# A change to a kernel

A Trainium2 kernel in raw Bass. Each change is traced through the code before it is run; then its result is given, and at the end why.

## The inputs

The reference program's inputs, by name, type and shape:

~~~text
x: float32 [625, 1024]
src: int32 [20000]
dst: int32 [20000]
edge_type_2: int32 [20000]
edge_type_8: int32 [20000]
L0_gnn_ln_weight: float32 [1024]
L0_gnn_W_rel: float32 [2, 1024, 286]
L0_gnn_W_root: float32 [1024, 286]
L0_gnn_conv_bias: float32 [286]
L0_gnn_wo_weight: float32 [286, 1024]
L1_gnn_weight: float32 [8, 1024, 1024]
L1_gnn_root: float32 [1024, 1024]
L1_gnn_bias: float32 [1024]
L1_gnn_w_gate: float32 [2048, 1024]
L1_gnn_b_gate: float32 [1024]
~~~

## The kernel

This version passes the check below. Parts that the changes do not touch are left out, as marked.

~~~python
import math
from contextlib import ExitStack
import concourse.bass as bass
from concourse import mybir
ALU = mybir.AluOpType
ACT = mybir.ActivationFunctionType
AX = mybir.AxisListType
F32 = mybir.dt.float32
BF16 = mybir.dt.bfloat16
F16 = mybir.dt.float16
I32 = mybir.dt.int32
RMAX = bass.bass_isa.ReduceOp.max
P = 128
NODES, D = 625, 1024
NT = -(-NODES // P)
NPAD = NT * P
TAIL = NODES - (NT - 1) * P
EVEN = TAIL // 16 * 16
DC = D // P
HALF = D // 2
F = 286
FC = -(-F // P)
FPAD = FC * P
R0, R1 = 2, 8
EDGES = 20000
RUN = 160
EP = EDGES // RUN
# ... lines 28 to 36 left out
PCOLS = PAIR * REL_ALL
# ... lines 38 to 40 left out
BANK_COLS = NT * BANK_NODES * REL_ALL
# ... lines 42 to 49 left out
OH_RING = 3
# ... lines 51 to 62 left out
U_W0, U_WO, U_ROOT, U_REL = 0, 1, 2, 4
F3 = (1 + R0) * F
FH = F3 // 2
# ... lines 66 to 68 left out
FB = HALF // 2
KB = DC // 2
RING_W = 8
STEPS = 8
B11, T2, B21, T1, T3, T4, B12, B22 = range(STEPS)
SEVEN = U_GU - U_REL
def weight_blocks(i):
    if isinstance(i, int) and i < U_REL:
        return 4 * (i - U_ROOT)
    if isinstance(i, int) and i >= U_GU:
        return 8 + STEPS * SEVEN + 4 * (i - U_GU)
    return 8 + STEPS * (i - U_REL)
def build(nc, x_d, src_d, dst_d, t2_d, t8_d, lnw_d, wrel_d, wroot_d, cb_d, wo_d,
          w1_d, root_d, b1_d, wg_d, bg_d, out_d):
    with ExitStack() as ctx:
# ... lines 84 to 92 left out
        xT = sb("xT", [P, 2, DC, NPAD], F16)
        stage = sb("stage", [P, 2, DC * HALF], F32)
        wsplit = sb("wsplit", [P, RING_W, 2, KB * FB], F16)
# ... lines 96 to 211 left out
        psP = ps("psP", [P, NT, 512], F32)
# ... lines 213 to 274 left out
        whi_ready = sem("whi_ready")
        wlo_ready = sem("wlo_ready")
        tdiff_ready = sem("tdiff_ready")
# ... lines 278 to 283 left out
        prod = sem("prod")
        p1_ready = sem("p1_ready")
        p16_ready = sem("p16_ready")
        p167_ready = sem("p167_ready")
# ... lines 288 to 290 left out
        p_lo = sem("p_lo")
# ... lines 292 to 318 left out
        root_full = sem("root_full")
        p_hi = sem("p_hi")
        root_done = sem("root_done")
# ... lines 322 to 348 left out
        def stage_of(i, slot):
            return root_stage if isinstance(i, int) and i == U_ROOT else stage[:, slot, :]
        def raw_block(i, slot, k, f):
            v = stage_of(i, slot).rearrange("p (c f) -> p c f", c=DC)
            return v[:, k * KB:(k + 1) * KB, f * FB:(f + 1) * FB]
        def split_block(s, a):
            return wsplit[:, s, a, :].rearrange("p (c f) -> p c f", c=KB)
        def t_block(n):
            return t_tmp[n].rearrange("p (c f) -> p c f", c=KB)
        RAW = [(0, 0), (0, 1), (1, 0), (1, 1)]
# ... lines 359 to 368 stand in the diff
            k0 = sum(sum(v) for v in BESIDE[:t]) + sum(BESIDE[t][:n])
            return [(k, k % 2) for k in range(k0, k0 + BESIDE[t][n])]
        def counted(t):
            return 2 * -(-P * (t + 1) // (BATCH * PAIR)) + 4
        def agg0_bank(n):
            return psA[:, n, :] if n < 2 else psP[:, 2 + n % 3, :]
# ... lines 375 to 378 left out
        REL = U_REL
# ... lines 380 to 393 left out
        def w0_load(engine, a, n, v):
            part = slice(W0_PARTS[a][0], W0_PARTS[a][1])
            engine.dma_start(unit_weights(U_W0)[0][:, part, n * F:(n + 1) * F],
                             by_chunk(v)[:, part, :]).then_inc(w0_loaded[a], 16)
# ... lines 398 to 401 left out
        def _(sp):
# ... lines 403 to 416 left out
            def load(i, slot, src):
                if not (isinstance(i, int) and i - 2 < U_REL):
                    sp.wait_ge(wlo_ready, weight_blocks(i - 1))
                sp.dma_start(stage[:, slot, :].rearrange("p (c f) -> p c f", c=DC), src).then_inc(stage_full[slot], 16)
            def turn_x(t):
                for a, ready in ((0, x_hi), (1, x_lo)):
                    sp.wait_ge(ready, t)
                    sp.dma_start_transpose(xT[:, a, :, t * P:(t + 1) * P], x_rows[:, a, :]).then_inc(xT_ready[t], 16)
# ... lines 425 to 443 left out
            for t in range(NT):
                sp.wait_ge(x1_ready, t + 1)
                sp.dma_start(x1_home[:, t, :], x[:, t, :]).then_inc(x1_kept, 16)
                if t == 0:
                    sp.wait_ge(wlo_ready, 4)
                for a, ready in ((0, x1_hi), (1, x1_lo)):
                    sp.wait_ge(ready, t + 1)
                    sp.dma_start_transpose(xT[:, a, :, t * P:(t + 1) * P], x1_rows[:, t, a, :]).then_inc(x1T_ready[t], 16)
            sp.wait_ge(wlo_ready, weight_blocks(U_REL))
# ... lines 453 to 458 left out
            sp.wait_ge(p_lo, 5 * 2 * R1)
# ... lines 460 to 462 left out
            def turn_u(t):
                for a, ready in ((0, us_hi), (1, us_lo)):
                    sp.wait_ge(ready, t + 1)
# ... lines 466 to 468 left out
            sp.wait_ge(prod, STEPS * SEVEN)
            sp.wait_ge(wlo_ready, weight_blocks(U_GU))
# ... lines 471 to 501 left out
        def _(act):
# ... lines 503 to 523 left out
            def spread_keys(n, types, bank, gathered):
                act.wait_ge(keys_gathered, gathered)
                nc.scalar.activation(key_spread[:, :, types],
                                     psP[:, bank, 0:NWIN].unsqueeze(2).broadcast_to([P, NWIN, n]),
                                     ACT.Copy).then_inc(keys_spread, 1)
            def split_hi():
                for g in range(2):
                    act.wait_ge(turned, g + 1)
                    nc.scalar.activation(xT[:, 0, 4 * g:4 * g + 4, 0:P],
# ... lines 533 to 542 left out
            def weight_sum(i, slot, loads, parts=range(4)):
                act.wait_ge(stage_full[slot], loads)
                st = stage_of(i, slot)
                for n in parts:
                    part = slice(n * KB * FB, (n + 1) * KB * FB)
                    if isinstance(i, int) and i < U_REL:
                        act.wait_ge(w_used, 1 + slot)
                        land = sp_mem[:, (8 * slot + n) * KB * FB:(8 * slot + n + 1) * KB * FB]
                    else:
                        act.wait_ge(wsum_ready, 4 * (i - U_ROOT) + n + 1)
                        land = p_land
                        if not (isinstance(i, int) and i < U_REL + 2):
                            land = dump[:, :]
                    nc.scalar.activation(land, st[:, part], ACT.Abs,
                                         accum_out=am[:, slot, n:n + 1]).then_inc(wsum_ready, 1)
            def raw_high(i, slot):
                act.wait_ge(scale_step, 4 * i + 4)
                for n, (k, f) in enumerate(RAW):
                    b = weight_blocks(i) + n
                    if i >= U_GU:
                        act.wait_ge(prod, STEPS * (SEVEN - 1) + b % RING_W + 1)
                    nc.scalar.activation(split_block(b % RING_W, 0), raw_block(i, slot, k, f), ACT.Copy,
                                         scale=sc_f[:, scale_col(i, slot), 2:3]).then_inc(whi_ready, 1)
            def step_high(j, slot, n, first=False):
# ... lines 567 to 573 stand in the diff
                                     scale=sc_f[:, scale_col(REL, slot), 2:3]).then_inc(whi_ready, 1)
            def copy_bank(m, bank, copied):
                src = psP[:, bank, 0:BANK_COLS].rearrange("p (s n r) -> p r s n", s=NT, n=BANK_NODES)
                nc.scalar.activation(cnt[:, :, :, bass.ts(m, BANK_NODES)], src, ACT.Copy).then_inc(copied, 1)
            def copy_batch(k, b):
                for i in range(2):
                    act.wait_ge(win_counted, 2 * k + (i + 1 + 4))
# ... lines 581 to 677 left out
            weight_sum(U_REL, 0, slot_load(U_REL))
            act.wait_ge(x1_kept, 16 * NT)
            for n, ready in ((0, 1), (1, 3), (2, 4)):
                act.wait_ge(stot_ready, ready)
                nc.scalar.activation(s_mem[:, n, 0, :, :], s_tot[n], ACT.Copy).then_inc(s_hi, 1)
            act.wait_ge(scale_step, 4 * U_REL + 4)
            for n in range(4):
                step_high(0, 0, n, first=True)
            weight_sum(U_REL + 1, 1, slot_load(U_REL + 1))
            act.wait_ge(stot_ready, 4)
            act.wait_ge(root_full, 2 * NT)
            nc.scalar.activation(xT[:, 0, 0:KB, 2 * P:4 * P], s_tot[3], ACT.Copy).then_inc(s_hi, 1)
            for n in range(4, STEPS):
                step_high(0, 0, n, first=True)
            act.wait_ge(rcnt_ready, 1)
            def bank(n):
                return psP[:, n, :].rearrange("p (t f) -> p t f", t=2)
            def rel_step(j, slot, loads, settled=True, sums_first=False):
                hi = p_part[slot][0]
                def high(dst, src, gain=1.0):
                    nc.scalar.activation(dst, src, ACT.Copy, scale=gain).then_inc(p_hi, 1)
# ... lines 699 to 731 stand in the diff
            rel_step(1, 1, slot_load(U_REL + 3), settled=False)
            rel_step(2, 0, slot_load(U_REL + 4))
            with act.Fori(0, R1 - 2) as k:
                for s in range(2):
                    rel_step(3 + 2 * k + s, 1 - s, slot_load(U_REL + 5 + s) + 16 * k)
            rel_step(2 * R1 - 1, 1, slot_load(U_GU - 1))
            def gate_first(h):
                j = 2 * R1 + h
                act.wait_ge(prod, STEPS * j + 1)
                act.wait_ge(gate_f_ready, h + 1)
                if h == 0:
                    act.wait_ge(agg_full, NT * (2 * R1 - 1))
                else:
                    act.wait_ge(agg_full, NT * 2 * R1)
                nc.scalar.activation(zx[h][:, 2:4, 0:FB], bank(0), ACT.Copy,
# ... lines 747 to 753 stand in the diff
            act.wait_ge(row_scaled, 1)
            def u_high(t):
                nc.scalar.activation(us[:, 0, t, :], u[:, t, :], ACT.Copy, scale=rows_f[:, 1, 2, t:t + 1]).then_inc(us_hi, 1)
            def u_tanh(t):
                act.wait_ge(us_lo, t + 1)
                nc.scalar.activation(u[:, t, :], u[:, t, :], ACT.Tanh).then_inc(tanh_ready, 1)
# ... lines 760 to 779 left out
        def _(pe):
            pe.wait_ge(ident_ready, P // QUAD)
            def gather(out, *parts):
# ... lines 783 to 785 left out
                for n, (f, w) in enumerate(terms):
                    last = nc.tensor.matmul(out, f, w, start=(n == 0), stop=(n == len(terms) - 1))
                return last
            def turn_first():
                pe.wait_ge(xs_ready, 1)
                for g in range(2):
                    for c in range(4):
                        last = nc.tensor.transpose(psA[:, g, c * P:(c + 1) * P], xs[:, (4 * g + c) * P:(4 * g + c + 1) * P],
                                                   ident[:, :])
                    last.then_inc(turned, 1)
            def count_batch(k, b):
                pe.wait_ge(onehot_ready, k + 1)
                for i in range(2):
                    pe.wait_ge(win_copied, 2 * k + (i + 1))
                    out = psP[:, 2 * b + i, 0:BANK_COLS].rearrange("p (s n r) -> p s (n r)", s=NT, n=BANK_NODES)
                    for j in range(BANK_WINS):
                        jj = i * BANK_WINS + j
                        last = nc.tensor.matmul(out[:, :, j * PCOLS:(j + 1) * PCOLS], oh_lo[k % OH_RING][:, jj, :],
                                                oh_key[k % OH_RING][:, jj, :].rearrange("p (s w) -> p s w", s=NT),
                                                start=(j == 0), stop=False, skip_group_check=True)
                    last.then_inc(win_counted, 1)
            def count_any():
                def quad(bank, q, first):
                    pe.wait_ge(any_ready, q + 1)
                    slot = q % ANY_RING
                    for e in range(ANY):
                        last = nc.tensor.matmul(psP[:, bank, 0:BANK_COLS], ring_lo[:, slot, e, :], ring_key[:, slot, e, :],
                                                start=(first and e == 0), stop=False, skip_group_check=True)
                    last.then_inc(any_used, 1)
# ... lines 815 to 821 left out
            def product(out, lhs, i, t, cols, part=None):
                _, hi, lo = unit_weights(i)
                chunks = FC if i == U_WO else DC
                for c in part or range(chunks):
                    for a, w, first in ((0, hi, c == 0), (0, lo, False), (1, hi, False)):
                        last = nc.tensor.matmul(out, lhs[:, a, c, bass.ts(t, P)], w[:, c, cols],
                                                start=first, stop=(c == chunks - 1 and a == 1))
                return last
            def raw_product(out, lhs, i, t):
                s0 = weight_blocks(i) % RING_W
                out = out.rearrange("p (k f) -> p k f", k=2)
                for c in range(DC):
                    s, cols = s0 + 2 * (c // KB), slice(c % KB * FB, (c % KB + 1) * FB)
                    for a, b, first in ((0, 0, c == 0), (0, 1, False), (1, 0, False)):
                        last = nc.tensor.matmul(out, lhs[:, a, c, bass.ts(t, P)], wsplit[:, s:s + 2, b, cols],
                                                start=first, stop=(c == DC - 1 and a == 1))
                return last
            def raw_quarter(out, lhs, i, t, f):
                s0 = weight_blocks(i) % RING_W + f
                for c in range(DC):
                    for a, b, first in ((0, 0, c == 0), (0, 1, False), (1, 0, False)):
                        last = nc.tensor.matmul(out, lhs[:, a, c, bass.ts(t, P)],
# ... lines 844 to 846 left out
            def blocks_ready(n):
                pe.wait_ge(whi_ready, n)
                pe.wait_ge(wlo_ready, n)
            def first_tile():
                pe.wait_ge(q_done, 3)
                pe.wait_ge(turned_split, 2)
                for c in range(DC):
                    pe.wait_ge(w0_lo, c + 1)
                    for h in range(2):
                        last = product(psA[:, h, 0:FH], xT, U_W0, 0, slice(h * FH, (h + 1) * FH), (c,))
                        if c == DC - 1:
                            last.then_inc(q_full, 1)
# ... lines 859 to 861 left out
            def count_tile(t):
                for n in range(4):
# ... lines 864 to 867 left out
                    for c in range(a * DC // 2, (a + 1) * DC // 2):
                        last = product(psA[:, h, 0:FH], xT, U_W0, t, slice(h * FH, (h + 1) * FH), (c,))
                    if a:
                        last.then_inc(q_full, 1)
# ... lines 872 to 884 left out
            gather(psP[:, 4, 0:NWIN], DST64, KEY8).then_inc(keys_gathered, 1)
            gather(psP[:, 3, 0:NWIN], DST64, KEY2).then_inc(keys_gathered, 1)
            pe.wait_ge(wrong_ready, 2)
            nc.tensor.matmul(psP[0:1, 2, 0:RUN + KT], ones[0:EP, :], wrong, start=True, stop=True).then_inc(wrong_counted, 1)
# ... lines 889 to 900 left out
            def degree(r, counts):
                for t in range(NT):
                    for s in range(NT):
                        last = nc.tensor.matmul(degrees[:, r, t:t + 1], counts[:, s, t * P:(t + 1) * P], ones[:, :],
# ... lines 905 to 916 left out
            def aggregate0(t):
                for r in range(R0):
# ... lines 919 to 921 left out
                    for s in range(NT):
                        for a in range(2):
                            last = nc.tensor.matmul(agg0_bank(n)[:, 0:F], cnt2[:, r, s, t * P:(t + 1) * P],
                                                    q_part[a][:, s, r * F:(r + 1) * F],
                                                    start=(s == 0 and a == 0), stop=(s == NT - 1 and a == 1))
                    last.then_inc(agg0_full, 1)
            def turn_y(t):
# ... lines 929 to 931 left out
                for c in range(FC):
                    last = nc.tensor.transpose(psA[:, t % 2, c * P:(c + 1) * P], acc0[:, t, c * P:(c + 1) * P], ident[:, :])
                last.then_inc(y_turned, 1)
            def wo_product(t):
# ... lines 936 to 942 left out
                for n in range(2 * t, 2 * t + 2):
                    if n >= NT:
                        pe.wait_ge(wo_added, n - NT + 1)
                    product(psP[:, n % NT, :], yT, U_WO, t, slice(n % 2 * HALF, (n % 2 + 1) * HALF)).then_inc(wo_full, 1)
            def root_product(t):
                if t == 0:
                    blocks_ready(4)
                pe.wait_ge(wo_added, NT + t + 1)
                pe.wait_ge(x1T_ready[t], 32)
                raw_product(psP[:, t, :], xT, U_ROOT, t).then_inc(root_full, 1)
# ... lines 953 to 956 left out
            for r in range(R0):
                last = degree(R1 + r, cnt2[:, r, :, :])
            last.then_inc(deg0_full, 1)
# ... lines 960 to 981 left out
            def seven(j):
                first = isinstance(j, int) and j == 0
                second = isinstance(j, int) and j == 1
                gate = isinstance(j, int) and j == 2 * R1 + 1
                def part(n, bank, col, lhs, first, done=False):
                    for tt in range(len(lhs)):
                        for c in range(KB):
                            for a, b in ((0, 0), (0, 1), (1, 0)):
                                last = nc.tensor.matmul(psP[:, bank, (col + tt) * FB:(col + tt + 1) * FB], lhs[tt](a, c),
                                                        split_block(n, b)[:, c, :],
                                                        start=(first and tt == 0 and c == 0 and a == 0 and b == 0),
                                                        stop=False, skip_group_check=True)
                    return last
                def x_tiles(k, *tiles):
                    return [lambda a, c, t=t: xT[:, a, k * KB + c, t * P:(t + 1) * P] for t in tiles]
                def s_tiles(n):
# ... lines 998 to 1051 stand in the diff
                    if not (first and t < 2):
                        pe.wait_ge(agg_done, NT * j + t - 1)
                    for s in range(NT):
                        for a in range(2):
                            last = nc.tensor.matmul(psA[:, (NT * h + t) % 2, :], cnt8[:, r, s, t * P:(t + 1) * P],
                                                    p_part[h][a][:, s, :], start=(s == 0 and a == 0), stop=(s == NT - 1 and a == 1))
                    last.then_inc(agg_full, 1)
            def rel_products(j):
                seven(j)
            blocks_ready(8)
            for t in range(NT):
                pe.wait_ge(root_done, t + 1)
                raw_product(psP[:, t, :], xT, U_ROOT + 1, t).then_inc(root_full, 1)
            seven(0)
            rel_products(1)
            aggregate(0, 0, 0, first=True)
# ... lines 1068 to 1079 left out
            def gate_product(n):
                t, h = GATE[n]
                pe.wait_ge(uT_ready[t], 32)
                if t == 0:
                    blocks_ready(weight_blocks(U_GU + h) + 4)
                if n >= NT:
                    pe.wait_ge(z_done, 1 + gate_turn(n - NT))
                raw_product(psP[:, n % NT, :], uT, U_GU + h, t).then_inc(z_full, 1)
            pe.wait_ge(p167_ready, 2 * R1 + 2)
# ... lines 1089 to 1096 left out
            for f in range(2):
                pe.wait_ge(z_done, 1 + gate_turn(NT - 1 + f))
                raw_quarter(psP[:, (2 * NT - 1 + f) % NT, 0:FB], uT, U_GU + 1, NT - 1, f).then_inc(z_full, 1)
        @block.vector
        def _(dve):
# ... lines 1102 to 1106 left out
            ts, stt, tt = nc.vector.tensor_scalar, nc.vector.scalar_tensor_tensor, nc.vector.tensor_tensor
# ... lines 1108 to 1112 left out
            def row_scales(dst, bits, ready=None, least=EXP_LEAST):
# ... lines 1114 to 1116 left out
                if ready:
                    last().then_inc(ready, 1)
                    dve.wait_ge(ready, 1)
                else:
                    step(last())
            def key_rows(out, nodes):
                v = out.rearrange("p (h n r) -> p h n r", h=NT, n=nodes)
                high = iota_lo[:, 0:NT].unsqueeze(2)
                for types in (slice(0, R1), slice(R1, REL_ALL)):
                    n = types.stop - types.start
                    last = stt(v[:, :, 0, types], high.broadcast_to([P, NT, n]), 8.0,
# ... lines 1128 to 1154 left out
            for k in range(KT + 1):
                last = ts(below[:, k, :], win_row[0:EP, :], firsts[:, k:k + 1], None, ALU.is_gt)
            step(last)
            tt(starts, below[:, 0:KT, :], below[:, 1:KT + 1, :], ALU.subtract).then_inc(starts_ready, 1)
# ... lines 1159 to 1165 left out
            tt(fields[:, KEY8, :], hi_int, edges[:, TYPE8, :], ALU.add).then_inc(fields_ready, 1)
            tt(fields[:, KEY2, :], hi_int, edges[:, TYPE2, :], ALU.add).then_inc(fields_ready, 1)
# ... lines 1168 to 1170 left out
            def order_checks():
                step(ts(tops[:, :], dst[:, STEP:RUN + 1:STEP], 1, None, ALU.bitwise_or))
                tt(wrong[:, 0:RUN], dst[:, 0:RUN], dst[:, 1:RUN + 1], ALU.is_gt).then_inc(wrong_ready, 1)
                tt(wrong[:, RUN:RUN + KT], tops[:, :], dst[:, P - 1:SPAN:STEP], ALU.is_ge).then_inc(wrong_ready, 1)
            def x_low(t):
# ... lines 1176 to 1179 left out
                stt(x_rows[:, 1, :], x[:, t, :], rstd[:, 0, t:t + 1], x_rows[:, 0, :], ALU.mult, ALU.subtract).then_inc(x_lo, 1)
            def split_lo(g):
                dve.wait_ge(turned_hi, g + 1)
                stt(xT[:, 1, 4 * g:4 * g + 4, 0:P], psA[:, g, :].rearrange("p (c n) -> p c n", c=4), X_GAIN,
                    xT[:, 0, 4 * g:4 * g + 4, 0:P], ALU.mult, ALU.subtract).then_inc(turned_split, 1)
            def unit_scale(i, slot, shape_of=None):
# ... lines 1186 to 1188 left out
                if isinstance(i, int) and i <= U_WO:
                    top = ar[:, slot, 0:1]
                else:
                    nc.vector.tensor_reduce(asum[:, slot:slot + 1], ar[:, slot, :], AX.X, ALU.add).then_inc(asum_ready, 1)
# ... lines 1193 to 1198 left out
            def wo_low():
                st, hi, lo = flat_weights(U_WO)
                dve.wait_ge(wo_hi, 1)
                stt(lo, st, sc_f[:, scale_col(U_WO, 1), 2:3], hi, ALU.mult, ALU.subtract).then_inc(wo_lo, 1)
            def raw_low(i, slot, blocks=range(4)):
                for n in blocks:
                    k, f = RAW[n]
                    b = weight_blocks(i) + n
                    dve.wait_ge(whi_ready, b + 1)
                    stt(split_block(b % RING_W, 1), raw_block(i, slot, k, f), sc_f[:, scale_col(i, slot), 2:3],
                        split_block(b % RING_W, 0), ALU.mult, ALU.subtract).then_inc(wlo_ready, 1)
            def step_low(j, slot, n):
                dve.wait_ge(whi_ready, weight_blocks(U_REL + j) + n + 1)
                stt(split_block(n, 1), step_block(REL, slot, n), sc_f[:, scale_col(REL, slot), 2:3],
                    split_block(n, 0), ALU.mult, ALU.subtract).then_inc(wlo_ready, 1)
            def first_diffs(j, slot):
                if not (isinstance(j, int) and j == 0):
                    dve.wait_ge(wlo_ready, weight_blocks(U_REL + j))
                tt(t_block(0), raw_block(REL, slot, 0, 1), raw_block(REL, slot, 0, 0), ALU.subtract).then_inc(tdiff_ready, 1)
                dve.wait_ge(tdiff_ready, 4 * j + 1)
# ... lines 1219 to 1231 stand in the diff
            dve.sem_inc(any_copied, 2)
            dve.sem_inc(q_done, 3)
            low_table = iota_lo[:, :].rearrange("p (a b) -> p a b", b=SUB).unsqueeze(1).broadcast_to([P, BATCH, P // SUB, SUB])
            key_table = win_key[:, :].rearrange("p (a r) -> p a r", r=REL_ALL).unsqueeze(1).broadcast_to(
                [P, BATCH, NT * PAIR, REL_ALL])
            def onehot_batch(k):
# ... lines 1238 to 1241 left out
                tt(oh_lo[k % OH_RING].rearrange("p j (a b) -> p j a b", b=SUB), low_table, low, ALU.is_equal)
                tt(oh_key[k % OH_RING].rearrange("p j (a r) -> p j a r", r=REL_ALL), key_table, key,
                   ALU.is_equal).then_inc(onehot_ready, 1)
            def onehot_any():
                e = slice(0, RUN)
                nc.vector.tensor_copy(any_f[:, :, 0], fields[:, LOW, e]).then_inc(any_keys, 1)
                tt(any_f[:, :, 1], fields[:, DST64, e], fields[:, KEY8, e], ALU.add).then_inc(any_keys, 1)
                tt(any_f[:, :, 2], fields[:, DST64, e], fields[:, KEY2, e], ALU.add).then_inc(any_keys, 1)
# ... lines 1250 to 1257 left out
                with dve.Fori(0, BANKS) as g:
                    base = any_base[0:EP, bass.ts(g, 1)]
                    with dve.Fori(0, RUN // ANY) as p:
# ... lines 1261 to 1263 left out
                        for n in range(ANY):
# ... lines 1265 to 1267 left out
                            for a, types in ((1, slice(0, R1)), (2, slice(R1, REL_ALL))):
                                last = ts(key[:, :, types], table[:, :, types], base, any_f[:, i, a:a + 1],
                                          ALU.add, ALU.is_equal)
                        last.then_inc(any_ready, 1)
            def first_sums(t, h):
# ... lines 1273 to 1276 left out
                stt(q_part[1][:, t, cols], src, PROD_GAIN, q_part[0][:, t, cols], ALU.mult, ALU.subtract).then_inc(q_done, 1)
            st0, hi0, lo0 = unit_weights(U_W0)
            def w0_sum(a, c0, c1):
                part = slice(c0, c1)
                dve.wait_ge(w0_loaded[a], 48)
                nc.vector.tensor_reduce(am0[:, part], st0[:, part, :], AX.X, ALU.add,
# ... lines 1283 to 1295 left out
            nc.vector.tensor_reduce(flag[:, :], psP[0:1, 2, 0:RUN + KT], AX.X, ALU.max).then_inc(flag_ready, 1)
# ... lines 1297 to 1308 left out
            def w0_low(*chunks):
                for c in chunks:
                    dve.wait_ge(w0_hi, c + 1)
                    stt(lo0[:, c, :], st0[:, c, :], w0_scale[:, c:c + 1], hi0[:, c, :], ALU.mult, ALU.subtract).then_inc(w0_lo, 1)
# ... lines 1313 to 1375 left out
            def y_low(t):
                dve.wait_ge(y_hi, t + 1)
                tt(yT[:, 1, :, t * P:(t + 1) * P], psA[:, t % 2, 0:FPAD].rearrange("p (c n) -> p c n", c=FC),
                   yT[:, 0, :, t * P:(t + 1) * P], ALU.subtract).then_inc(y_lo, 1)
# ... lines 1380 to 1400 left out
            def wo_add(t, h):
# ... lines 1402 to 1405 left out
                stt(xv, psP[:, n % NT, :], cy[:, t:t + 1], xv, ALU.mult, ALU.add).then_inc(wo_added, 1)
# ... lines 1407 to 1414 left out
            def x1_low(t):
                dve.wait_ge(x1_ready, t + 1)
                dve.wait_ge(x1_hi, t + 1)
                stt(x1_rows[:, t, 1, :], x[:, t, :], X1_GAIN, x1_rows[:, t, 0, :], ALU.mult, ALU.subtract).then_inc(x1_lo, 1)
# ... lines 1419 to 1436 left out
            def root_out(h, t):
                k = NT * h + t + 1
                dve.wait_ge(root_full, k)
                stt(u[:, t, h * HALF:(h + 1) * HALF], psP[:, t, :], ci[:, 3:4], vec[:, h * HALF:(h + 1) * HALF],
                    ALU.mult, ALU.add).then_inc(root_done, 1)
            def root_factor(h):
                if h:
                    dve.wait_ge(root_done, NT)
                step(ts(ci[:, 3:4], sc_f[:, scale_col(REL, h), 3:4], 1.0 / X1_GAIN, None, ALU.mult))
            def x_block(a, k, b):
                return xT[:, a, k * KB:(k + 1) * KB, 2 * b * P:2 * (b + 1) * P]
            A11, A12, A21, A22 = (0, 0), (1, 0), (0, 1), (1, 1)
            def s_sum(n, plus, other, op):
                step(tt(s_tot[n], x_block(0, *plus), x_block(0, *other), op))
                step(tt(s_tot[n], s_tot[n], x_block(1, *plus), ALU.add))
                tt(s_tot[n], s_tot[n], x_block(1, *other), op).then_inc(stot_ready, 1)
            def agg_coef(j, r, slot):
                if not (isinstance(j, int) and j == 0):
                    dve.wait_ge(agg_done, NT * j)
                ts(coef[:, :], rcnt[:, r, :], sc_f[:, scale_col(REL, slot), 3:4], 1.0 / (X1_GAIN * PROD1_GAIN),
                   ALU.mult, ALU.mult).then_inc(coef_ready, 1)
            def agg_add(j, h, *tiles):
                if tiles[0] == 0:
                    dve.wait_ge(coef_ready, j + 1)
                for t in tiles:
                    uv = u[:, t, h * HALF:(h + 1) * HALF]
                    dve.wait_ge(agg_full, NT * j + t + 1)
                    stt(uv, psA[:, (NT * h + t) % 2, :], coef[:, t:t + 1], uv, ALU.mult, ALU.add).then_inc(agg_done, 1)
            def s_low(n, hi, lo):
                dve.wait_ge(s_hi, n + 1)
                tt(lo, s_tot[n], hi, ALU.subtract).then_inc(s_lo, 1)
            def bank(n):
                return psP[:, n, :].rearrange("p (t f) -> p t f", t=2)
            def rel_step(j, slot, agg=None, sums_first=False):
                hi, lo = p_part[slot]
                left, right, low_rows, high_rows = slice(0, FB), slice(FB, HALF), slice(0, 2), slice(2, 4)
                def rest(n, rows, cols, src, gain=1.0):
                    dve.wait_ge(p_hi, 5 * j + n)
                    stt(lo[:, rows, cols], src, gain, hi[:, rows, cols], ALU.mult, ALU.subtract).then_inc(p_lo, 1)
                if agg:
                    agg_coef(agg[0], agg[1], 1 - slot)
                def sum_16():
                    dve.wait_ge(prod, STEPS * j + 2)
                    dve.wait_ge(p1_ready, j + 1)
                    stt(p16_tmp, bank(1), PROD1_GAIN, p1_tmp, ALU.mult, ALU.add).then_inc(p16_ready, 1)
                def sum_22():
                    dve.wait_ge(prod, STEPS * j + 5)
                    stt(p1_tmp, bank(1), PROD1_GAIN, p1_tmp, ALU.mult, ALU.add).then_inc(p167_ready, 1)
                    dve.wait_ge(p167_ready, j + 1)
                    stt(c22[:, :, :], bank(2), PROD1_GAIN, p1_tmp, ALU.mult, ALU.add).then_inc(c22_ready, 1)
                if sums_first:
                    if j:
                        dve.wait_ge(p_lo, 5 * j)
# ... lines 1490 to 1519 stand in the diff
                if agg:
                    if sums_first:
                        agg_add(agg[0], 1 - slot, 0)
                    rest(4, *short)
# ... lines 1524 to 1538 stand in the diff
            for t in range(4):
                dve.wait_ge(x1T_ready[t], 32)
            s_sum(0, A11, A21, ALU.subtract)
            s_sum(3, A22, A21, ALU.add)
            root_out(0, 1)
            dve.wait_ge(stot_ready, 2)
            step(tt(s_tot[1], s_tot[3], x_block(0, *A11), ALU.subtract))
            tt(s_tot[1], s_tot[1], x_block(1, *A11), ALU.subtract).then_inc(stot_ready, 1)
            root_out(0, 2)
            dve.wait_ge(stot_ready, 3)
            step(tt(s_tot[2], x_block(0, *A12), s_tot[1], ALU.subtract))
            tt(s_tot[2], s_tot[2], x_block(1, *A12), ALU.add).then_inc(stot_ready, 1)
# ... lines 1551 to 1553 left out
            root_out(0, 4)
            unit_scale(U_REL, 0)
            dve.wait_ge(x1_kept, 16 * NT)
            first_diffs(0, 0)
            root_factor(1)
            root_out(1, 0)
            for n in range(2):
# ... lines 1561 to 1571 stand in the diff
            step(ts(rc, psC[:, 0:R1 * NT], 1.0, None, ALU.max))
            nc.vector.reciprocal(rc, rc).then_inc(rcnt_ready, 1)
            dve.wait_ge(rcnt_ready, 1)
            s_low(3, xT[:, 0, 0:KB, 2 * P:4 * P], xT[:, 1, 0:KB, 2 * P:4 * P])
            for n in range(4, STEPS):
                step_low(0, 0, n)
            rel_step(0, 0, sums_first=True)
            rel_step(1, 1, (0, 0), sums_first=True)
# ... lines 1580 to 1584 left out
            def bias_of(h, f):
                return vec[:, h * HALF + f * FB:h * HALF + (f + 1) * FB].unsqueeze(1).broadcast_to([P, 2, FB])
            def gate_factor(h):
                ts(gate_f[:, h:h + 1], sc_f[:, scale_col(REL, h), 3:4], 1.0 / X1_GAIN, None,
                   ALU.mult).then_inc(gate_f_ready, 1)
                dve.wait_ge(gate_f_ready, h + 1)
            def gate_16(h):
                j, f = 2 * R1 + h, gate_f[:, h:h + 1]
                dve.wait_ge(prod, STEPS * j + 2)
                dve.wait_ge(p1_ready, j + 1)
                stt(zx[h][:, 0:2, FB:HALF], bank(1), f, zx[h][:, 2:4, 0:FB], ALU.mult, ALU.add).then_inc(p16_ready, 1)
            def gate_11(h):
                j, f = 2 * R1 + h, gate_f[:, h:h + 1]
                dve.wait_ge(prod, STEPS * j + 3)
                stt(zx[h][:, 0:2, 0:FB], bank(0), f, bias_of(h, 0), ALU.mult, ALU.add)
            def gate_22(h):
                j, f = 2 * R1 + h, gate_f[:, h:h + 1]
                dve.wait_ge(prod, STEPS * j + 5)
                left, right = zx[h][:, 2:4, 0:FB], zx[h][:, 2:4, FB:HALF]
                stt(left, bank(1), f, left, ALU.mult, ALU.add).then_inc(p167_ready, 1)
                dve.wait_ge(p167_ready, j + 1)
                stt(right, bank(2), f, left, ALU.mult, ALU.add).then_inc(c22_ready, 1)
            def gate_21(h):
                j, f = 2 * R1 + h, gate_f[:, h:h + 1]
                left, right = zx[h][:, 2:4, 0:FB], zx[h][:, 2:4, FB:HALF]
                dve.wait_ge(prod, STEPS * j + 6)
                stt(left, bank(3), f, left, ALU.mult, ALU.add).then_inc(c21_ready, 1)
            def gate_12(h):
                j, f = 2 * R1 + h, gate_f[:, h:h + 1]
                left, right = zx[h][:, 2:4, 0:FB], zx[h][:, 2:4, FB:HALF]
                dve.wait_ge(c22_ready, j + 1)
                tt(right, right, bias_of(h, 1), ALU.add)
                dve.wait_ge(c21_ready, j + 1)
                tt(left, left, bias_of(h, 0), ALU.add)
                right = zx[h][:, 0:2, FB:HALF]
                dve.wait_ge(prod, STEPS * (j + 1))
                dve.wait_ge(p16_ready, j + 1)
                stt(right, bank(2), f, right, ALU.mult, ALU.add).then_inc(c12_ready, 1)
                stt(zx[h][:, 4, :], psP[:, 4, :], f, vec[:, h * HALF:(h + 1) * HALF], ALU.mult, ALU.add)
                dve.wait_ge(c12_ready, j + 1)
                tt(right, right, bias_of(h, 1), ALU.add).then_inc(zx_done, 1)
            agg_coef(2 * R1 - 1, R1 - 1, 1)
# ... lines 1627 to 1652 stand in the diff
            for t in range(NT):
                step(nc.vector.tensor_reduce(rowmax[:, 1, t:t + 1], u[:, t, :], AX.X, ALU.max, apply_absolute_value=True))
                if t == 3:
                    gate_16(1)
            row_scales([rows[:, 1, a, :] for a in range(4)], rowmax[:, 1, :].bitcast(I32), row_scaled)
            def u_low(t):
                dve.wait_ge(us_hi, t + 1)
                stt(us[:, 1, t, :], u[:, t, :], rows_f[:, 1, 2, t:t + 1], us[:, 0, t, :], ALU.mult, ALU.subtract).then_inc(us_lo, 1)
# ... lines 1661 to 1670 left out
            step(ts(cz[:, 0, :], rows_f[:, 1, 3, :], sc_f[:, scale_col(REL, 0), 3:4], None, ALU.mult))
            def tanh_less_x(t):
                dve.wait_ge(x1_back[t], 16)
                dve.wait_ge(tanh_ready, t + 1)
                tt(u[:, t, :], u[:, t, :], x[:, t, :], ALU.subtract).then_inc(diff_ready, 1)
# ... lines 1676 to 1679 left out
            step(ts(cz[:, 1, :], rows_f[:, 1, 3, :], sc_f[:, scale_col(REL, 1), 3:4], None, ALU.mult))
# ... lines 1681 to 1684 left out
            def z_end(t, h, f, bank, full, done=None):
                c = slice(0, HALF) if f is None else slice(f * FB, (f + 1) * FB)
                cols = slice(h * HALF + c.start, h * HALF + c.stop)
                dve.wait_ge(z_full, full)
                z = stt(zx[h][:, t, c], psP[:, bank, 0:c.stop - c.start], cz[:, h, t:t + 1], zx[h][:, t, c], ALU.mult, ALU.add)
# ... lines 1690 to 1694 left out
                step(tt(zx[h][:, t, c], zx[h][:, t, c], u[:, t, cols], ALU.mult))
                step(stt(x[:, t, cols], x[:, t, cols], 2.0, zx[h][:, t, c], ALU.mult, ALU.add))
            def z_ahead(t, h):
                cols = slice(h * HALF, (h + 1) * HALF)
                dve.wait_ge(diff_ready, t + 1)
                step(tt(zx[h][:, t, :], zx[h][:, t, :], u[:, t, cols], ALU.mult))
                step(stt(x[:, t, cols], x[:, t, cols], 2.0, zx[h][:, t, :], ALU.mult, ALU.add))
            def z_last(t, h, f, bank, full):
                c = slice(f * FB, (f + 1) * FB)
                cols = slice(h * HALF + c.start, h * HALF + c.stop)
                dve.wait_ge(z_full, full)
                step(stt(zx[h][:, t, c], psP[:, bank, 0:FB], cz[:, h, t:t + 1], u[:, t, cols], ALU.mult, ALU.mult))
                step(tt(x[:, t, cols], x[:, t, cols], zx[h][:, t, c], ALU.add))
# ... lines 1708 to 1735 left out
            for h in range(2):
                xv = x[:, t, h * HALF:(h + 1) * HALF]
                ts(xv, xv, mv[:, 1, t, 0:1], rstd[:, 2, t:t + 1], ALU.subtract, ALU.mult).then_inc(last_ready, 1)
# ... lines 1739 to 1755 left out
~~~

## The check

Each version is built for the chip and then run in the instruction-level simulator with its race detector on. The run must end, and the outputs must be finite and agree with the reference within bounds. A version can fail by a data race, a semaphore race, a deadlock, NaN or inf, wrong values, a read of memory that it has not written, or a refusal by the build. The simulator fills memory that was never written with NaN and refuses most reads of bytes that still belong to an earlier tile. The race detector takes semaphore waits and drains, with what follows from them, as order. Queue order serves between TensorE's matmuls and transposes, except in the row-tile case below; on another engine it does not order a compute instruction's write after an earlier compute instruction's read, whatever the distance. It also counts as data races, when nothing orders them, two engines on one PSUM bank and 32-partition quadrant, reads included; two matmuls from different row tiles of one tiling mode into one bank and quadrant; and two Pool instructions in which different Q7 cores both read or both write the same 16 partitions, the cores being counted from each operand's start partition. A wait on an engine's compute instruction covers its earlier compute instructions. Most reads of SBUF or PSUM bytes last written under another tensor's name are refused, padding included.

## Change 1, to the kernel above

~~~diff
--- before.py
+++ after.py
@@ -359,10 +359,15 @@
         def step_block(i, slot, n):
             if n in (T1, T3):
                 return t_block(0)
-            if n == T2:
+            if n in (T2, T4):
                 return t_block(1)
-            return raw_block(i, slot, *{B11: (0, 0), B12: (0, 1), B21: (1, 0), B22: (1, 1), T4: (1, 0)}[n])
-        TDIFF = {T1: 1, T2: 2, T4: 3, T3: 4}
+            return raw_block(i, slot, *{B11: (0, 0), B12: (0, 1), B21: (1, 0), B22: (1, 1)}[n])
+        TDIFF = {T1: 1, T2: 2, T3: 3, T4: 4}
+        FIRST_ORDER = (B11, T2, B21, T1, T3, T4, B12, B22)
+        ORDER = (T2, T1, T3, T4, B11, B12, B21, B22)
+        FREE = {B11: 7, T2: 2, B21: 8, T1: 4, T3: 5, T4: 6, B12: 7, B22: 8}
+        def split_at(j, n):
+            return (FIRST_ORDER if isinstance(j, int) and j == 0 else ORDER).index(n) + 1
         def scale_col(i, slot):
             return i if i <= U_WO else 2 + slot
         def part_batches(t, n):
@@ -567,7 +572,7 @@
                 if first:
                     act.wait_ge(root_full, NT if n < 4 else 2 * NT)
                 else:
-                    act.wait_ge(prod, STEPS * (j - 1) + n + 1)
+                    act.wait_ge(prod, STEPS * (j - 1) + FREE[n])
                 if n in TDIFF:
                     act.wait_ge(tdiff_ready, 4 * j + TDIFF[n])
                 nc.scalar.activation(split_block(n, 0), step_block(REL, slot, n), ACT.Copy,
@@ -699,33 +704,33 @@
                 act.wait_ge(prod, STEPS * j + 1)
                 nc.scalar.activation(p1_tmp, bank(0), ACT.Copy, scale=PROD1_GAIN).then_inc(p1_ready, 1)
                 act.wait_ge(scale_step, 4 * (j + U_REL + 1) + 4)
-                step_high(j + 1, 1 - slot, 0)
-                step_high(j + 1, 1 - slot, 1)
+                step_high(j + 1, 1 - slot, T2)
                 act.wait_ge(prod, STEPS * j + 3)
                 if settled:
                     act.wait_ge(agg_full, NT * (j - 1))
                 high(hi[:, 0:2, 0:FB], bank(0), PROD1_GAIN)
-                step_high(j + 1, 1 - slot, 2)
-                step_high(j + 1, 1 - slot, 3)
+                step_high(j + 1, 1 - slot, T1)
+                step_high(j + 1, 1 - slot, T3)
                 if sums_first:
                     weight_sum(j + (U_REL + 2), slot, loads, parts=(0, 1))
                 act.wait_ge(c22_ready, j + 1)
                 high(hi[:, 2:4, FB:HALF], c22[:, :, :])
+                step_high(j + 1, 1 - slot, T4)
                 if sums_first:
                     weight_sum(j + (U_REL + 2), slot, loads, parts=(2, 3))
                     act.wait_ge(prod, STEPS * (j + 1))
                     high(hi[:, 4, :], psP[:, 4, :], PROD1_GAIN)
-                step_high(j + 1, 1 - slot, 4)
                 act.wait_ge(c21_ready, j + 1)
                 high(hi[:, 2:4, 0:FB], p1_tmp)
-                step_high(j + 1, 1 - slot, 5)
+                step_high(j + 1, 1 - slot, B11)
+                step_high(j + 1, 1 - slot, B12)
                 if not sums_first:
                     act.wait_ge(prod, STEPS * (j + 1))
                     high(hi[:, 4, :], psP[:, 4, :], PROD1_GAIN)
                 act.wait_ge(c12_ready, j + 1)
                 high(hi[:, 0:2, FB:HALF], p16_tmp)
-                step_high(j + 1, 1 - slot, 6)
-                step_high(j + 1, 1 - slot, 7)
+                step_high(j + 1, 1 - slot, B21)
+                step_high(j + 1, 1 - slot, B22)
                 if not sums_first:
                     weight_sum(j + (U_REL + 2), slot, loads)
             rel_step(0, 0, slot_load(U_REL + 2), settled=False, sums_first=True)
@@ -747,7 +752,7 @@
                                      scale=gate_f[:, h:h + 1]).then_inc(p1_ready, 1)
             gate_first(0)
             act.wait_ge(scale_step, 4 * (U_GX + 1) + 4)
-            for n in range(STEPS):
+            for n in ORDER:
                 step_high(2 * R1 + 1, 1, n)
             weight_sum(U_GU, 0, slot_load(U_GU))
             gate_first(1)
@@ -998,54 +1003,68 @@
                     return [lambda a, c, t=t: s_mem[:, n, a, c, t * P:(t + 1) * P] for t in range(2)]
                 S3, S2, S4 = range(3)
                 Z, X, Y, W, V = range(NT)
-                b0 = weight_blocks(U_REL + j)
+                def ready(n):
+                    blocks_ready(weight_blocks(U_REL + j) + split_at(j, n))
+                def wide(k, n0, n1, start, stop=False):
+                    for c in range(KB):
+                        for a, b in ((0, 0), (0, 1), (1, 0)):
+                            last = nc.tensor.matmul(psP[:, V, :].rearrange("p (k f) -> p k f", k=2),
+                                                    xT[:, a, k * KB + c, (NT - 1) * P:NT * P],
+                                                    wsplit[:, n0:n1 + 1:n1 - n0, b, c * FB:(c + 1) * FB],
+                                                    start=(start and c == 0 and a == 0 and b == 0),
+                                                    stop=False, skip_group_check=True)
+                    return last
                 if first:
                     pe.wait_ge(root_done, NT + 1)
                 elif gate:
                     pe.wait_ge(zx_done, 1)
                 else:
                     pe.wait_ge(p_lo, 5 * (j - 1) + 1)
-                blocks_ready(b0 + 1)
-                part(B11, Z, 0, x_tiles(0, 0, 1), True)
-                if second:
-                    pe.wait_ge(p167_ready, j)
-                    blocks_ready(b0 + 2)
-                    part(T2, X, 0, s_tiles(S2), True)
-                if first:
-                    pe.wait_ge(root_done, 2 * NT)
-                elif not gate:
-                    pe.wait_ge(p_lo, 5 * (j - 1) + (3 if second else 4))
-                part(B11, V, 0, x_tiles(0, 4), True).then_inc(prod, 2 if second else 1)
+                ready(B11)
+                last = part(B11, Z, 0, x_tiles(0, 0, 1), True)
+                if gate:
+                    last = part(B11, V, 0, x_tiles(0, 4), True)
+                last.then_inc(prod, 1)
                 if first:
                     pe.wait_ge(s_lo, 3)
                 else:
                     pe.wait_ge(p167_ready, j)
-                if not second:
-                    blocks_ready(b0 + 2)
-                    part(T2, X, 0, s_tiles(S2), True).then_inc(prod, 1)
-                blocks_ready(b0 + 3)
-                part(B21, V, 0, x_tiles(1, 4), False)
+                ready(T2)
+                part(T2, X, 0, s_tiles(S2), True).then_inc(prod, 1)
+                ready(B21)
+                if gate:
+                    part(B21, V, 0, x_tiles(1, 4), False)
                 pe.wait_ge(p1_ready, j + 1)
                 part(B21, Z, 0, x_tiles(1, 0, 1), False).then_inc(prod, 1)
                 if first:
                     pe.wait_ge(s_lo, 4)
+                    pe.wait_ge(root_done, 2 * NT)
                 else:
                     pe.wait_ge(c12_ready, j)
-                blocks_ready(b0 + 4)
+                ready(T1)
                 part(T1, Y, 0, x_tiles(0, 2, 3), True).then_inc(prod, 1)
-                blocks_ready(b0 + 5)
+                ready(T3)
                 pe.wait_ge(p16_ready, j + 1)
                 part(T3, X, 0, s_tiles(S3), False).then_inc(prod, 1)
-                blocks_ready(b0 + 6)
+                ready(T4)
                 if not first:
                     pe.wait_ge(c21_ready, j)
                 part(T4, W, 0, x_tiles(1, 2, 3), True).then_inc(prod, 1)
-                blocks_ready(b0 + 7)
-                part(B12, V, 1, x_tiles(0, 4), False).then_inc(prod, 1)
-                blocks_ready(b0 + 8)
+                ready(B12)
+                if gate:
+                    part(B12, V, 1, x_tiles(0, 4), False).then_inc(prod, 1)
+                else:
+                    if not first:
+                        pe.wait_ge(p_lo, 5 * (j - 1) + (3 if second else 4))
+                    wide(0, B11, B12, True).then_inc(prod, 1)
+                ready(B22)
                 pe.wait_ge(c22_ready, j + 1)
-                part(B22, Y, 0, s_tiles(S4), False)
-                part(B22, V, 1, x_tiles(1, 4), False).then_inc(prod, 1)
+                last = part(B22, Y, 0, s_tiles(S4), False)
+                if gate:
+                    last = part(B22, V, 1, x_tiles(1, 4), False)
+                else:
+                    last = wide(1, B21, B22, False)
+                last.then_inc(prod, 1)
             def aggregate(j, r, h, first=False):
                 pe.wait_ge(p_lo, 5 * (j + 1))
                 for t in range(NT):
@@ -1219,13 +1238,12 @@
                 tt(t_block(1), raw_block(REL, slot, 1, 1), t_block(0), ALU.subtract).then_inc(tdiff_ready, 1)
             def third_diff(j, slot):
                 dve.wait_ge(tdiff_ready, 4 * j + 2)
-                dve.wait_ge(wlo_ready, weight_blocks(U_REL + j) + B21 + 1)
-                v = raw_block(REL, slot, 1, 0)
-                tt(v, v, t_block(1), ALU.subtract).then_inc(tdiff_ready, 1)
+                dve.wait_ge(wlo_ready, weight_blocks(U_REL + j) + split_at(j, T1))
+                tt(t_block(0), raw_block(REL, slot, 1, 1), raw_block(REL, slot, 0, 1), ALU.subtract).then_inc(tdiff_ready, 1)
             def fourth_diff(j, slot):
                 dve.wait_ge(tdiff_ready, 4 * j + 3)
-                dve.wait_ge(wlo_ready, weight_blocks(U_REL + j) + T1 + 1)
-                tt(t_block(0), raw_block(REL, slot, 1, 1), raw_block(REL, slot, 0, 1), ALU.subtract).then_inc(tdiff_ready, 1)
+                dve.wait_ge(wlo_ready, weight_blocks(U_REL + j) + split_at(j, T2))
+                tt(t_block(1), raw_block(REL, slot, 1, 0), t_block(1), ALU.subtract).then_inc(tdiff_ready, 1)
             dve.sem_inc(win_counted, 4)
             dve.sem_inc(win_copied, 4)
             dve.sem_inc(any_used, ANY_RING)
@@ -1490,30 +1508,28 @@
                     sum_16()
                 unit_scale(j + (U_REL + 1), 1 - slot, REL)
                 first_diffs(j + 1, 1 - slot)
-                step_low(j + 1, 1 - slot, 0)
                 if not sums_first:
                     sum_16()
-                step_low(j + 1, 1 - slot, 1)
+                step_low(j + 1, 1 - slot, T2)
                 rest(1, low_rows, left, bank(0), PROD1_GAIN)
-                step_low(j + 1, 1 - slot, 2)
+                step_low(j + 1, 1 - slot, T1)
+                third_diff(j + 1, 1 - slot)
                 if sums_first:
                     sum_22()
-                third_diff(j + 1, 1 - slot)
-                step_low(j + 1, 1 - slot, 3)
+                step_low(j + 1, 1 - slot, T3)
                 fourth_diff(j + 1, 1 - slot)
                 if not sums_first:
                     sum_22()
                 short = (4, slice(0, HALF), psP[:, 4, :], PROD1_GAIN)
                 rest(2, high_rows, right, c22[:, :, :])
-                if not sums_first:
-                    step_low(j + 1, 1 - slot, 4)
+                step_low(j + 1, 1 - slot, T4)
                 dve.wait_ge(prod, STEPS * j + 6)
                 stt(p1_tmp, bank(3), PROD1_GAIN, p1_tmp, ALU.mult, ALU.add).then_inc(c21_ready, 1)
-                if sums_first:
-                    if not agg:
-                        rest(3, *short)
-                    step_low(j + 1, 1 - slot, 4)
+                if sums_first and not agg:
+                    rest(3, *short)
                 rest(3 if agg else 4, high_rows, left, p1_tmp)
+                step_low(j + 1, 1 - slot, B11)
+                step_low(j + 1, 1 - slot, B12)
                 dve.wait_ge(prod, STEPS * (j + 1))
                 dve.wait_ge(p16_ready, j + 1)
                 stt(p16_tmp, bank(2), PROD1_GAIN, p16_tmp, ALU.mult, ALU.add).then_inc(c12_ready, 1)
@@ -1524,15 +1540,12 @@
                 rest(5, low_rows, right, p16_tmp)
                 if agg and not sums_first:
                     agg_add(agg[0], 1 - slot, 0)
-                step_low(j + 1, 1 - slot, 5)
+                step_low(j + 1, 1 - slot, B21)
                 if agg:
                     agg_add(agg[0], 1 - slot, 1)
-                step_low(j + 1, 1 - slot, 6)
+                step_low(j + 1, 1 - slot, B22)
                 if agg:
-                    agg_add(agg[0], 1 - slot, 2)
-                step_low(j + 1, 1 - slot, 7)
-                if agg:
-                    agg_add(agg[0], 1 - slot, 3, 4)
+                    agg_add(agg[0], 1 - slot, 2, 3, 4)
             dve.wait_ge(bias_loaded, 16)
             root_factor(0)
             root_out(0, 0)
@@ -1561,11 +1574,11 @@
                 step_low(0, 0, n)
             root_out(1, 1)
             step_low(0, 0, 2)
-            third_diff(0, 0)
             root_out(1, 2)
             step_low(0, 0, 3)
             root_out(1, 3)
             root_out(1, 4)
+            third_diff(0, 0)
             fourth_diff(0, 0)
             dve.wait_ge(deg_full, R1)
             rc = rcnt[:, :, :].rearrange("p r t -> p (r t)")
@@ -1627,26 +1640,25 @@
             gate_factor(0)
             unit_scale(U_GX + 1, 1)
             first_diffs(2 * R1 + 1, 1)
-            step_low(2 * R1 + 1, 1, 0)
             gate_16(0)
-            step_low(2 * R1 + 1, 1, 1)
+            step_low(2 * R1 + 1, 1, T2)
             dve.wait_ge(gate_bias_loaded, 16)
             gate_11(0)
-            step_low(2 * R1 + 1, 1, 2)
+            step_low(2 * R1 + 1, 1, T1)
             third_diff(2 * R1 + 1, 1)
-            step_low(2 * R1 + 1, 1, 3)
+            step_low(2 * R1 + 1, 1, T3)
             fourth_diff(2 * R1 + 1, 1)
             gate_22(0)
-            step_low(2 * R1 + 1, 1, 4)
+            step_low(2 * R1 + 1, 1, T4)
             gate_21(0)
+            step_low(2 * R1 + 1, 1, B11)
+            step_low(2 * R1 + 1, 1, B12)
             gate_12(0)
             agg_add(2 * R1 - 1, 1, 0)
-            step_low(2 * R1 + 1, 1, 5)
+            step_low(2 * R1 + 1, 1, B21)
             agg_add(2 * R1 - 1, 1, 1)
-            step_low(2 * R1 + 1, 1, 6)
-            agg_add(2 * R1 - 1, 1, 2)
-            step_low(2 * R1 + 1, 1, 7)
-            agg_add(2 * R1 - 1, 1, 3, 4)
+            step_low(2 * R1 + 1, 1, B22)
+            agg_add(2 * R1 - 1, 1, 2, 3, 4)
             gate_factor(1)
             unit_scale(U_GU, 0)
             dve.wait_ge(agg_done, 2 * R1 * NT)
~~~

### Trace

1. Hunks in the diff's order.
- `step_block`, `TDIFF`: T4 moves to `t_block(1)`. T3 becomes difference 3 and T4 difference 4. New names: `FIRST_ORDER`, `ORDER`, `FREE`, `split_at`.
- `step_high`: the `prod` wait uses `FREE[n]`.
- ACT `rel_step` and the loop after `gate_first(0)`: highs run in the order T2, T1, T3, T4, B11, B12, B21, B22.
- PE `seven`: new `ready(n)`. New `wide` uses bank V = 4 and slots (0, 6) or (2, 7). Waits on `p_lo` and `root_done` move.
- `third_diff`, `fourth_diff`: new sources, `t_block` targets and `wlo_ready` waits.
- DVE `rel_step`: lows in the new order.
- DVE start-up: `third_diff(0, 0)` comes later.
- DVE gate section: the same new order of lows.

2. Numbers. `B11, T2, B21, T1, T3, T4, B12, B22 = range(STEPS)` gives B11=0, T2=1, B21=2, T1=3, T3=4, T4=5, B12=6, B22=7. These remain the slot numbers in `wsplit`. `weight_blocks(U_REL + j)` is 8 + 8j: 8 for j=0, 16 for j=1, 24 for j=2. In `FIRST_ORDER` each position equals the slot number. In `ORDER` it does not: T2 is 1st, T1 2nd, T3 3rd, T4 4th, B11 5th, B12 6th, B21 7th, B22 8th.

3. Are the operands of `wide` legal and do they hold the right blocks? `wsplit[:, n0:n1 + 1:n1 - n0, b, ...]` with (0, 6) is `0:7:6`, slots 0 and 6. With (2, 7) it is `2:8:5`, slots 2 and 7. The right operand is [P, 2, FB] and the output is one 512-column fp32 bank, a split that `raw_product` also forms. `k=0` pairs x chunks 0..KB-1 with B11 and B12; `k=1` pairs the upper chunks with B21 and B22. Columns 0:FB receive B11 and B21, columns FB:HALF receive B12 and B22. The sums are the intended ones.

4. Can `wide` overwrite bank 4 before its old contents are read? For j=0, `pe.wait_ge(root_done, 2 * NT)` stands before T1, hence before `wide`, and covers `root_out(1, 4)`. For j=1, `p_lo` at 3 covers `rest(3, *short)` of step 0 (lows 1, 2, short, 4, 5). For j=2 and later, `p_lo` at 5(j-1)+4 covers `rest(4, *short)`. Only the first matmul of `wide(0, ...)` has `start=True`, and its zero region is bank 4 alone, so no other open group loses its bits. This place holds.

5. Are slots released late enough? Outside the gate, slots 0 and 6 are last read by `wide(0, ...)`, which gives `prod` 7; `FREE` has 7 for both. Slots 2 and 7 are last read at 8, and `FREE` has 8. T2, T1, T3, T4 have 2, 4, 5, 6, equal to their places in the `seven` order. These agree.

6. Start-up, j=0. ACT makes highs n=0..3 with `tdiff_ready` needs of at most 2. DVE lows wait on `whi_ready` 9, 10, 11, 12 and give `wlo_ready` the same values. `third_diff(0, 0)` waits `wlo_ready` 8 + `split_at(0, T1)` = 12, reached by `step_low(0, 0, 3)`, which itself waited for ACT's T1 high. Overwriting `t_block(0)` is therefore ordered after its readers. `fourth_diff(0, 0)` waits `tdiff_ready` 3 and `wlo_ready` 10, then rewrites `t_block(1)` after T2's readers. ACT's T3 and T4 highs find `tdiff_ready` 3 and 4. Lows 4..7 wait for 13..16 in matching order. Start-up finishes.

7. Do the lows and highs still pair up for j=1? `step_low` is printed and no hunk touches it:
`dve.wait_ge(whi_ready, weight_blocks(U_REL + j) + n + 1)`.
It adds the slot number n, not `split_at(j, n)`. The hunk offsets confirm that nothing changed there: offset 5 after the first hunk, plus 14 in `seven`, makes 19, and 1219 becomes 1238.

8. Trip `rel_step(0, 0, ...)`, ACT side. After `p1_ready`, `step_high(1, 1, T2)` waits `prod` 2 and `tdiff_ready` 4+2 = 6, giving `whi_ready` 17. ACT then waits `prod` 3, writes `high` 1, and `step_high(1, 1, T1)` waits `prod` 4 and `tdiff_ready` 5, giving 18. Next, `step_high(1, 1, T3)` waits `prod` 5 and `tdiff_ready` 4+3 = 7.

9. Same trip, DVE side. `first_diffs(1, 1)` brings `tdiff_ready` to 6. `step_low(1, 1, T2)` waits `whi_ready` 16+1+1 = 18. ACT reaches 18 without further help: PE needs only `p1_ready`, `s_lo` 4, `root_done` 10 and `whi_ready` and `wlo_ready` 12 for `prod` 4, all given earlier. So that low runs late but runs, and `wlo_ready` becomes 17. `rest(1, ...)` finds `p_hi` 1. Then `step_low(1, 1, T1)` waits `whi_ready` 16+3+1 = 20.

10. Who can raise `whi_ready` from 18 to 20? Only ACT's T3 and T4 highs for j=1. T3 needs `tdiff_ready` 7, whose only producer is `third_diff(1, 1)`, issued on DVE after the very `step_low(1, 1, T1)` that is waiting. ACT is in order and cannot pass its T3 wait. DVE waits at 20, ACT waits at 7. PE may finish T3 of step 0 and raise `prod` to 5, which breaks neither wait. PE's T4 and B12 of step 0 can run too, but B22 waits `c22_ready`, which DVE issues later. The cycle is closed.

11. Could an early increment from elsewhere rescue it? `tdiff_ready` is incremented once per difference, four for each j; j=0 gave 4 and `first_diffs(1, 1)` gives 2, total 6. The printed `sem_inc` preloads name `win_counted`, `win_copied`, `any_used`, `any_copied` and `q_done`, not these two. `whi_ready` stands at 8+8 = 16 before the trip, so 20 is not already met.

12. Does something fail sooner? Up to this point the changed accesses are the j=0 differences (ordered, step 6), the shifted V waits (step 4), T2's slot 1 rewritten after `prod` 2, and T1's slot 3 rewritten after `prod` 4. No race is seen there. The new slices show no illegal operand, so the build has no evident reason to refuse.

13. Forecast: on every schedule the first relation step stops, with DVE held on `whi_ready` 20 and ACT on `tdiff_ready` 7. A data race or wrong value would need an unseen earlier fault; the printed lines lead to a deadlock.

Verdict before the run: it deadlocks (chance of passing: 2 in 100).

### Result

The version failed with a data race.

~~~text
PsumBankConflict: PSUM bank conflict (core 0): PE WRITE(psP) and the earlier DVE READ(psP) both use PSUM bank 1, partitions 0-31, and nothing orders them: the earlier instruction is DVE instruction #288 and engine PE is only synchronized with DVE instructions through #287.
Prior Instruction I-6308 : DVE TensorScalarPtr wait:S[root_full]>=7 out=[dt.float32@cu_mem_set+14336:[[17920, 128], [1, 512]]] in=[dt.float32@psP_set+512:[[2560, 128], [1, 512]], dt.float32@ci_set+3:[[4, 128], [1, 1]], dt.float32@vec_set+512:[[1024, 128], [1, 512]]] op0=AluOpType.mult reverse0=False op1=AluOpType.add reverse1=False apply_transpose=False is_tensor_scalar_addr=False is_scalar_tensor_tensor=True is_tensor_tensor_scan=False negate_second_output=False  update:S[root_done]++1
Current Instruction I-2943 :  PE Matmult wait:S[wlo_ready]>=10 out=[dt.float32@psP_set+512:[[2560, 128], [1, 256]]] in=[dt.float16@wsplit_set+2048:[[16384, 128], [1, 256]], dt.float16@x_set+2048:[[10240, 128], [1, 128]]] start_tensor_calc=True stop_tensor_calc=False tile_size=(128, 128) tile_position=(0, 0) 
~~~

## Why change 1 failed

Another version passed the same check. Against the failing version:

~~~diff
--- before.py
+++ after.py
@@ -1027,6 +1027,7 @@
                 last.then_inc(prod, 1)
                 if first:
                     pe.wait_ge(s_lo, 3)
+                    pe.wait_ge(root_done, NT + 2)
                 else:
                     pe.wait_ge(p167_ready, j)
                 ready(T2)
@@ -1227,7 +1228,7 @@
                     stt(split_block(b % RING_W, 1), raw_block(i, slot, k, f), sc_f[:, scale_col(i, slot), 2:3],
                         split_block(b % RING_W, 0), ALU.mult, ALU.subtract).then_inc(wlo_ready, 1)
             def step_low(j, slot, n):
-                dve.wait_ge(whi_ready, weight_blocks(U_REL + j) + n + 1)
+                dve.wait_ge(whi_ready, weight_blocks(U_REL + j) + split_at(j, n))
                 stt(split_block(n, 1), step_block(REL, slot, n), sc_f[:, scale_col(REL, slot), 2:3],
                     split_block(n, 0), ALU.mult, ALU.subtract).then_inc(wlo_ready, 1)
             def first_diffs(j, slot):
~~~

For j=0, `part(T2, X, 0, s_tiles(S2), True)` writes PSUM bank 1. The DVE instruction `root_out(1, 1)` reads that bank, waits `root_full` 7 and raises `root_done` to 7.

Before the T2 write, PE waits only for `root_done` `NT + 1` = 6, `s_lo` 3 and `ready(T2)`, which is `wlo_ready` 8 + 2 = 10. `step_low(0, 0, 1)` supplies that 10, and DVE issues `root_out(1, 1)` directly after it. This matches the message: PE knows DVE through #287, the reader is #288, and the matmul waits `wlo_ready` 10.

The earlier kernel had the same T2 write and the same read. Its `pe.wait_ge(root_done, 2 * NT)` stood before `part(B11, V, ...)`, so it also preceded T2. The change moved that wait down to T1.

The repair's `pe.wait_ge(root_done, NT + 2)`, value 7, orders the read before the write. That is a cure.

The deciding rule is in the message and the PSUM page of the Trainium skill: two engines on one bank and quadrant must be ordered. A chip can be harmed, since that page gives `PSUM_COLLISION` and wrong read data for overlap. The matmul may also replace sums not yet read.

The trace in hindsight. Step 12 went wrong: "No race is seen there." Its list took in the shifted waits only for V, as step 4 had. Neither step asked which other writes the moved `pe.wait_ge(root_done, 2 * NT)` used to precede. T2 into bank 1 was one. Comparing `root_done` 6 with the value 7 that `root_out(1, 1)` gives, and `wlo_ready` 10 with its producer just before that read, would have shown the gap.

Step 13's claim that nothing but a deadlock was met first falls with it, because T2 of j=0 precedes the first relation step's later waits.

Steps 7 to 11 recount correctly. DVE's T1 low would wait `whi_ready` 20 while ACT's T3 high waits `tdiff_ready` 7, whose producer comes after that low. This is a second, later fault (not run, as the race stopped the check). The passing version does not have it: `split_at(j, n)` makes that wait 16 + 2 = 18.

To carry over. When a wait is moved down an engine's stream, list every PSUM bank written between its old and new place. For each bank, compare the remaining semaphore values with the one its last reader on another engine gives.
